# A change to a kernel

A Trainium2 kernel in Tile for eight cores. Each change is traced through the code before it is run; then its result is given, and at the end why.

## The inputs

From the reference program:

~~~python
kernel_name = 'mk_prb_d1_jaxref_r8_2f543c'
~~~

The reference program's inputs, by name, type and shape, before any split over the cores:

~~~text
L0_attn_hidden_states: bfloat16 [4, 512, 256]
L0_attn_Wq: bfloat16 [256, 4096]
L0_attn_Wk: bfloat16 [256, 512]
L0_attn_Wv: bfloat16 [256, 512]
L0_attn_Wo: bfloat16 [4096, 256]
L0_attn_q_norm_w: bfloat16 [128]
L0_attn_k_norm_w: bfloat16 [128]
L0_ffn_w_gating: bfloat16 [2, 256, 1024]
L0_ffn_w_linear: bfloat16 [1024, 256]
~~~

## The kernel

This version passes the check below.

~~~python
from contextlib import ExitStack
import ml_dtypes
import numpy as np
import concourse.tile as tile
from concourse import bass, mybir
from concourse.replica_groups import CoreAddress, get_dma_mask_from_physical, logical_to_physical_core_id
BF = mybir.dt.bfloat16
F32 = mybir.dt.float32
U16 = mybir.dt.uint16
I32 = mybir.dt.int32
ALU = mybir.AluOpType
ACTF = mybir.ActivationFunctionType
ET = mybir.EngineType
P = 128
NT = 4
EPS_LN = 1e-5
EPS_RMS = 1e-6
NARM = 256
GROUP = [list(range(8))]
LAG = 3
DEN_MAX = 1e20
def input_shard_spec():
    b = ("core_a", "core_b")
    return {
        "L0_attn_hidden_states": (b, None, None),
        "L0_attn_Wq": (None, "hbm"),
        "L0_attn_Wk": (None, "hbm"),
        "L0_attn_Wv": (None, "hbm"),
        "L0_attn_Wo": ("hbm", None),
        "L0_ffn_w_gating": (None, None, "hbm"),
        "L0_ffn_w_linear": ("hbm", None),
    }
def _rope():
    inv = (1.0 / 1000000.0 ** (np.arange(0, 128, 2, dtype=np.float32) / 128)).astype(np.float32)
    f = np.outer(np.arange(512, dtype=np.float32), inv).astype(np.float32)
    e = np.concatenate([f, f], -1).T
    s = np.sin(e)
    s[:64] *= -1
    return np.ascontiguousarray(np.stack([np.cos(e), s], 1).astype(ml_dtypes.bfloat16))
def _to_rank0(arm, rank):
    base = arm.logical - arm.logical % 8
    dst = logical_to_physical_core_id(base, arm.node_id_4)
    src = logical_to_physical_core_id(base + rank, arm.node_id_4)
    to = CoreAddress.from_physical(dst)
    return to.pnc, to.rid, get_dma_mask_from_physical(src, dst)
def kernel(tc: tile.TileContext, ins: dict, outs: list) -> None:
    nc = tc.nc
    out = outs[0]
    hid = ins["L0_attn_hidden_states"]
    V, S, G, T, SP = nc.vector, nc.scalar, nc.gpsimd, nc.tensor, nc.sync
    with ExitStack() as ctx:
        cctx = ExitStack()
        cst = ctx.enter_context(tc.tile_pool(name="cst", bufs=1))
        wk = ctx.enter_context(tc.tile_pool(name="wk", bufs=2))
        psQ = ctx.enter_context(tc.tile_pool(name="psQ", bufs=2, space=bass.MemoryType.PSUM))
        psB = ctx.enter_context(tc.tile_pool(name="psB", bufs=1, space=bass.MemoryType.PSUM))
        psS = ctx.enter_context(tc.tile_pool(name="psS", bufs=2, space=bass.MemoryType.PSUM))
        psO = ctx.enter_context(tc.tile_pool(name="psO", bufs=1, space=bass.MemoryType.PSUM))
        psT = ctx.enter_context(tc.tile_pool(name="psT", bufs=1, space=bass.MemoryType.PSUM))
        def c(shape, dt, name):
            return cst.tile(shape, dt, name=name)
        x_sb = c([P, NT, 256], BF, "x_sb")
        wk_sb = c([P, 2, 256], BF, "wk_sb")
        wv_sb = c([P, 2, 256], BF, "wv_sb")
        rp = c([P, 2, 512], BF, "rp")
        wrow = c([1, 2, 256], BF, "wrow")
        one = c([1, 1], BF, "one")
        wq_sb = c([P, 2, 2048], BF, "wq_sb")
        wg_sb = c([P, 4, 512], BF, "wg_sb")
        wl_sb = c([P, 4, 256], BF, "wl_sb")
        wo_sb = c([P, 16, 256], BF, "wo_sb")
        ident = c([P, P], BF, "ident")
        swp = c([P, P], BF, "swp")
        inv128 = c([P, 1], BF, "inv128")
        wf = c([P, 4], F32, "wf")
        epsc = c([P, 2], F32, "epsc")
        tabs = [c([P, 2, 512], BF, "tab0"), c([P, 2, 512], BF, "tab1")]
        xn32 = c([P, NT, 256], F32, "xn32")
        xnb = c([P, NT, 256], BF, "xnb")
        xm = c([P, NT, 256], BF, "xm")
        xq = c([P, NT, 256], BF, "xq")
        xT = c([P, 2, 512], BF, "xT")
        xqT = c([P, 2, 512], BF, "xqT")
        kf = c([P, 2, 512], BF, "kf")
        rk = c([P, 2, 4], F32, "rk")
        v1 = c([P, NT, 2, 130], BF, "v1")
        wgq = c([P, 4, 512], BF, "wgq")
        wgm = c([P, 4, 512], BF, "wgm")
        wlq = c([P, 1024], BF, "wlq")
        wlm = c([P, 1024], BF, "wlm")
        gl = c([P, 4, 512], BF, "gl")
        ab = c([P, 4, 512], BF, "ab")
        am = c([P, 4, 512], BF, "am")
        act = c([P, 4, 512], BF, "act")
        oT = c([P, 16, 512], BF, "oT")
        qfs = c([P, 16, 512], BF, "qfs")
        kfn = c([P, 2, 512], BF, "kfn")
        ok = c([P, 4], F32, "ok")
        okb = c([P, 1], BF, "okb")
        flag = c([1, 16], F32, "flag")
        flags = c([1, 8, 16], F32, "flags")
        flagi = c([1, 1], I32, "flagi")
        mine_all = c([P, NT, 256], BF, "mine_all")
        recs = c([P, 16, 4], F32, "recs")
        mines = {qt: c([P, 256], BF, f"mine{qt}") for qt in range(NT)}
        recvs = {qt: c([P, 8, 256], BF, f"recv{qt}") for qt in range(NT)}
        rope = nc.inline_tensor(_rope(), name="rope_table")
        def v3(a):
            return a.rearrange("p (j n) -> p j n", j=4)
        units = [dict(kind="k", g=g) for g in range(2)]
        for qt in range(NT - 1, -1, -1):
            for u4 in range(4):
                units.append(dict(kind="q", qt=qt, u4=u4, g=u4 // 2))
        NU = len(units)
        def get(i):
            return units[i] if 0 <= i < NU else None
        def pe_proj(u):
            ps = u["ps"] = psQ.tile([P, 512], F32, name="qps", tag="qps")
            if u["kind"] == "k":
                for k in range(2):
                    T.matmul(ps[:], wk_sb[:, k, u["g"] * P : (u["g"] + 1) * P], xT[:, k, :], start=(k == 0), stop=(k == 1))
            else:
                qt = u["qt"]
                for j in range(4):
                    h = u["u4"] * 4 + j
                    for k in range(2):
                        T.matmul(ps[:, j * P : (j + 1) * P], wq_sb[:, k, h * P : (h + 1) * P], xT[:, k, qt * P : (qt + 1) * P], start=(k == 0), stop=(k == 1))
        def act_evac(u):
            u["qb"] = wk.tile([P, 512], BF, name="qb", bufs=5)
            u["sq"] = wk.tile([P, 512], BF, name="sq", bufs=3)
            u["qs"] = wk.tile([P, 512], BF, name="qs", bufs=5)
            S.copy(out=u["qb"][:], in_=u["ps"][:])
            if u["kind"] == "q":
                S.activation(out=u["sq"][:], in_=u["ps"][:], func=ACTF.Square)
            else:
                G.tensor_tensor(out=u["sq"][:], in0=u["qb"][:], in1=u["qb"][:], op=ALU.mult)
            if u.get("pe_swap"):
                return
            SP.dma_start(out=u["qs"][0:64, :], in_=u["qb"][64:128, :])
            SP.dma_start(out=u["qs"][64:128, :], in_=u["qb"][0:64, :])
        def tab_of(u, i):
            if u["kind"] == "k":
                return v3(tabs[1][:, i, :])
            return tabs[0][:, i, u["qt"] * P : (u["qt"] + 1) * P].unsqueeze(1).to_broadcast([P, 4, P])
        def pe_swap(u):
            u["qs"] = psS.tile([P, 512], F32, name="qsp", tag="s")
            T.matmul(u["qs"][:], swp[:], u["qb"][:], start=True, stop=True)
        def pe_ssq(u):
            pool, tag = (psB, "ss") if u["kind"] == "q" else (psT, "tp")
            u["ss"] = pool.tile([P, 512], F32, name="ss" + u["kind"], tag=tag)
            for j in range(4):
                T.matmul(u["ss"][:, j : j + 1], u["sq"][:, j * P : (j + 1) * P], inv128[:], start=True, stop=True)
        def act_rsqrt(u):
            ln = wk.tile([P, 4], F32, name="ln")
            S.activation(out=ln[:], in_=u["ss"][:, 0:4], func=ACTF.Ln, bias=epsc[:, 0:1])
            if u["kind"] == "k":
                dst = rk[:, u["g"], :]
            else:
                u["rq"] = wk.tile([P, 4], BF, name="rq")
                dst = u["rq"][:]
            S.activation(out=dst, in_=ln[:], func=ACTF.Exp, scale=-0.5)
        def pe_bcast(u):
            for j in range(4):
                T.matmul(u["ss"][:, j * P : (j + 1) * P], u["rq"][:, j : j + 1].to_broadcast([P, P]), ident[:], start=True, stop=True)
        def dve_t(u):
            u["t"] = wk.tile([P, 512], BF, name="rt", bufs=4)
            V.tensor_tensor(out=v3(u["t"][:]), in0=v3(u["qb"][:]), in1=tab_of(u, 0), op=ALU.mult)
        def pool_u(u, eng=None):
            u["u"] = wk.tile([P, 512], BF, name="ru", bufs=4)
            (eng or G).tensor_tensor(out=v3(u["u"][:]), in0=v3(u["qs"][:]), in1=tab_of(u, 1), op=ALU.mult)
        def dve_fin(u, mid=None):
            if u["kind"] == "k":
                V.tensor_tensor(out=kf[:, u["g"], :], in0=u["t"][:], in1=u["u"][:], op=ALU.add)
                return
            V.tensor_tensor(out=u["t"][:], in0=u["t"][:], in1=u["u"][:], op=ALU.add)
            if mid:
                mid()
            u["qf"] = qfs[:, u["qt"] * 4 + u["u4"], :]
            V.tensor_tensor(out=u["qf"], in0=u["t"][:], in1=u["ss"][:], op=ALU.mult)
        def pe_s(u, kt):
            s = psS.tile([P, 512], F32, name="s", tag="s")
            u.setdefault("s", {})[kt] = s
            T.matmul(s[:], kf[:, u["g"], kt * P : (kt + 1) * P], u["qf"], start=True, stop=True)
        def act_exp(u, kt):
            pt = wk.tile([P, 512], BF, name=f"pt{kt}", tag=f"pt{kt}", bufs=3)
            u.setdefault("pt", {})[kt] = pt
            S.activation(out=pt[:], in_=u["s"][kt][:], func=ACTF.Exp, scale=rk[:, u["g"], kt : kt + 1])
        def pool_mask(u):
            pt = u["pt"][u["qt"]]
            G.affine_select(out=pt[:], in_=pt[:], compare_op=ALU.is_ge, fill=0.0, base=0, pattern=[[0, 4], [1, P]], channel_multiplier=-1)
        def pe_pv(u, b):
            if b == 0:
                u["o"] = psO.tile([P, 2, 512], F32, name="o", tag="o")
            qt = u["qt"]
            kts = kt_order(qt)[1:] + [qt]
            for j in (2 * b, 2 * b + 1):
                for i, kt in enumerate(kts):
                    T.matmul(u["o"][:, b, (j % 2) * 129 : (j % 2) * 129 + 129], u["pt"][kt][:, j * P : (j + 1) * P], v1[:, kt, u["g"], 0:129], start=(i == 0), stop=(i == qt))
        def kt_order(qt):
            return [qt] + list(range(qt))
        def dve_norm(u, mid=None):
            ov = u["o"][:, :, 0:258].rearrange("p b (j e) -> p b j e", j=2)
            rec = recs[:, u["qt"] * 4 + u["u4"], :].rearrange("p (b j o) -> p b j o", b=2, o=1)
            V.reciprocal(out=rec, in_=ov[:, :, :, 128:129])
            if mid:
                mid()
            u["on"] = wk.tile([P, 512], BF, name="on", bufs=3)
            V.tensor_tensor(out=u["on"][:].rearrange("p (b j d) -> p b j d", b=2, j=2), in0=ov[:, :, :, 0:128], in1=rec.to_broadcast([P, 2, 2, 128]), op=ALU.mult)
        def pe_tr(u):
            u["tp"] = psT.tile([P, 4, P], BF, name="tpo", tag="tp")
            for j in range(4):
                T.transpose(u["tp"][:, j, :], u["on"][:, j * P : (j + 1) * P], ident[:])
        def dve_ot(u):
            V.tensor_copy(out=oT[:, u["u4"] * 4 : u["u4"] * 4 + 4, u["qt"] * P : (u["qt"] + 1) * P], in_=u["tp"][:])
        def y_mm(y, qt, ffn_part, heads, start, stop):
            jobs = [(act[:, m, qt * P : (qt + 1) * P], wlq[:, m * 256 : (m + 1) * 256]) for m in range(4)] if ffn_part else []
            jobs += [(oT[:, h, qt * P : (qt + 1) * P], wo_sb[:, h, :]) for h in heads]
            for i, (l, r) in enumerate(jobs):
                T.matmul(y, l, r, start=start and i == 0, stop=stop and i == len(jobs) - 1)
        def y_evac(y, qt, first=True):
            if first:
                V.scalar_tensor_tensor(out=mines[qt][:], in0=x_sb[:, qt, :], scalar=0.5, in1=y, op0=ALU.mult, op1=ALU.add)
            else:
                V.tensor_tensor(out=mines[qt][:], in0=mines[qt][:], in1=y, op=ALU.add)
        def y_out(qt, ffn_part=True, heads=range(16), first=True):
            y = psT.tile([P, 256], F32, name="y", tag="tp")
            y_mm(y[:], qt, ffn_part, heads, True, True)
            y_evac(y[:], qt, first)
        def e4m3_m(m, src):
            V.tensor_scalar(m.bitcast(U16), src.bitcast(U16), 0x7F80, None, ALU.bitwise_and)
            V.tensor_scalar(m, m, 2.0**-6, 24.0, ALU.max, ALU.mult)
        def e4m3_r(dst, src, m):
            V.tensor_tensor(out=dst, in0=src, in1=m, op=ALU.add)
            V.tensor_tensor(out=dst, in0=dst, in1=m, op=ALU.subtract)
        bgq, pbgq = [], []
        def quant2(pairs, pool_sub):
            for dst, src, eb, m in pairs:
                bgq.append(lambda m=m, eb=eb: V.tensor_scalar(m.bitcast(U16), eb.bitcast(U16), 0x7F80, None, ALU.bitwise_and))
            for dst, src, eb, m in pairs:
                bgq.append(lambda m=m: V.tensor_scalar(m, m, 2.0**-6, 24.0, ALU.max, ALU.mult))
            for dst, src, eb, m in pairs:
                bgq.append(lambda dst=dst, src=src, m=m: V.tensor_tensor(out=dst, in0=src, in1=m, op=ALU.add))
                if pool_sub:
                    bgq[-1].then_pool = lambda dst=dst, m=m: G.tensor_tensor(out=dst, in0=dst, in1=m, op=ALU.subtract)
            for dst, src, eb, m in pairs:
                if not pool_sub:
                    bgq.append(lambda dst=dst, src=src, m=m: V.tensor_tensor(out=dst, in0=dst, in1=m, op=ALU.subtract))
        def pop(k=1):
            for _ in range(k):
                if bgq:
                    f = bgq.pop(0)
                    f()
                    if hasattr(f, "then_pool"):
                        pbgq.append(f.then_pool)
        def xq_tr():
            tp = psT.tile([P, NT, 2, P], BF, name="tpq", tag="tp")
            for t in range(NT):
                for k in range(2):
                    T.transpose(tp[:, t, k, :], xq[:, t, k * P : (k + 1) * P], ident[:])
            V.tensor_copy(out=xqT[:].rearrange("p k (t q) -> p t k q", t=NT), in_=tp[:])
        def ffn():
            S.preload_act_table_set("gelu_apprx_tanh_and_others")
            go = psO.tile([P, 2, 512], F32, name="go", tag="o")
            for mp in range(2):
                for mm in range(2):
                    m = mp * 2 + mm
                    gp = psS.tile([P, 512], F32, name="gp", tag="s")[:] if mp == 0 else go[:, mm, :]
                    for k in range(2):
                        T.matmul(gp, wgq[:, k, m * P : (m + 1) * P], xqT[:, k, :], start=(k == 0), stop=(k == 1))
                    S.activation(out=gl[:, m, :], in_=gp, func=ACTF.Gelu_apprx_tanh)
                for mm in range(2):
                    m = mp * 2 + mm
                    up = psQ.tile([P, 512], F32, name="up", tag="qps")
                    for k in range(2):
                        T.matmul(up[:], wgq[:, 2 + k, m * P : (m + 1) * P], xqT[:, k, :], start=(k == 0), stop=(k == 1))
                    V.tensor_tensor(out=ab[:, m, :], in0=gl[:, m, :], in1=up[:], op=ALU.mult)
            S.preload_act_table_set("natural_log_exp_and_others")
        def send(qt):
            for arm in tc.SwitchCoreId([ET.Pool], n=NARM):
                rank = arm.logical % 8
                if rank:
                    pnc, rid, mask = _to_rank0(arm, rank)
                    cc.remote_dma(recvs[qt][:, rank, :], mines[qt][:], remote_sem=cc.sems[qt], pid=pnc, routing_id=rid, dma_engine_mask=mask)
                else:
                    total = sum(_to_rank0(arm, r)[2].bit_count() for r in range(1, 8))
                    cc.wait_entry_barrier(synchronizes=[recvs[qt][:]])
                    cc.wait_inc(cc.sems[qt], total, acquire=[recvs[qt][:]])
        def check_dens():
            V.tensor_reduce(out=ok[:, 0:1], in_=recs[:].rearrange("p u j -> p (u j)"), op=ALU.max, axis=mybir.AxisListType.X)
            V.tensor_reduce(out=ok[:, 1:2], in_=recs[:].rearrange("p u j -> p (u j)"), op=ALU.min, axis=mybir.AxisListType.X)
            V.tensor_scalar(ok[:, 2:3], ok[:, 0:1], DEN_MAX, None, ALU.is_le)
            V.scalar_tensor_tensor(out=okb[:], in0=ok[:, 1:2], scalar=1.0 / DEN_MAX, in1=ok[:, 2:3], op0=ALU.is_ge, op1=ALU.mult)
            fp = psS.tile([P, 512], F32, name="fp", tag="s")
            T.matmul(fp[0:1, 0:1], okb[:], inv128[:], start=True, stop=True)
            V.tensor_scalar(flag[:], fp[0:1, 0:1].to_broadcast([1, 16]), -128.0, 128.0, ALU.mult, ALU.add)
            cc.remote_dma_broadcast_einops(flags[:], flag[:], remote_sem=cc.sems[NT], repeat="R p f -> S p R f")
        def final(qt, rc, own=True):
            rv = rc[qt][:].rearrange("p (b two) f -> p b two f", two=2)
            fin = wk.tile([P, 4, 256], BF, name="fin")
            if own:
                V.tensor_tensor(out=fin[:, 0, :], in0=mines[qt][:], in1=rc[qt][:, 1, :], op=ALU.add)
                V.tensor_tensor(out=fin[:, 1:4, :], in0=rv[:, 1:4, 0, :], in1=rv[:, 1:4, 1, :], op=ALU.add)
            else:
                V.tensor_tensor(out=fin[:], in0=rv[:, :, 0, :], in1=rv[:, :, 1, :], op=ALU.add)
            SP.dma_start(out=out[:, qt * P : (qt + 1) * P, :].rearrange("b p f -> p b f"), in_=fin[:])
        def fallback():
            for g in range(2):
                rkb = wk.tile([P, 4], BF, name="rkb")
                V.tensor_copy(out=rkb[:], in_=rk[:, g, :])
                bc = psB.tile([P, 512], F32, name="bc", tag="ss")
                for j in range(4):
                    T.matmul(bc[:, j * P : (j + 1) * P], rkb[:, j : j + 1].to_broadcast([P, P]), ident[:], start=True, stop=True)
                V.tensor_tensor(out=kfn[:, g, :], in0=kf[:, g, :], in1=bc[:], op=ALU.mult)
            qff = qfs[:].rearrange("p u n -> p (u n)")
            with tc.For_i(0, 8) as hh:
                for qt in range(NT):
                    for g in range(2):
                        nk = (qt + 1) * P
                        s = psS.tile([P, 512], F32, name="sfb", tag="s")
                        T.matmul(s[:, 0:nk], qff[:, bass.ds(hh * P + (qt * 2048 + g * 1024), P)], kfn[:, g, 0:nk], start=True, stop=True)
                        sf = wk.tile([P, 512], F32, name="sf")
                        V.tensor_copy(out=sf[:, 0:nk], in_=s[:, 0:nk])
                        G.affine_select(out=sf[:, nk - P : nk], in_=sf[:, nk - P : nk], compare_op=ALU.is_ge, fill=-3.0e38, base=0, pattern=[[-1, P]], channel_multiplier=1)
                        nm = wk.tile([P, 2], F32, name="nm")
                        V.tensor_reduce(out=nm[:, 0:1], in_=sf[:, 0:nk], op=ALU.max, axis=mybir.AxisListType.X)
                        V.tensor_scalar(nm[:, 1:2], nm[:, 0:1], -1.0, None, ALU.mult)
                        p = wk.tile([P, 512], BF, name="pfb")
                        S.activation(out=p[:, 0:nk], in_=sf[:, 0:nk], func=ACTF.Exp, bias=nm[:, 1:2])
                        tp = psT.tile([P, 4, P], BF, name="tfb", tag="tp")
                        for kt in range(qt + 1):
                            T.transpose(tp[:, kt, :], p[:, kt * P : (kt + 1) * P], ident[:])
                        pt = wk.tile([P, 4, P], BF, name="ptf")
                        V.tensor_copy(out=pt[:, 0 : qt + 1, :], in_=tp[:, 0 : qt + 1, :])
                        o = psO.tile([P, 2, 512], F32, name="ofb", tag="o")
                        for kt in range(qt + 1):
                            T.matmul(o[:, 0, 0:129], pt[:, kt, :], v1[:, kt, g, 0:129], start=(kt == 0), stop=(kt == qt))
                        rec = wk.tile([P, 1], F32, name="recf")
                        V.reciprocal(out=rec[:], in_=o[:, 0, 128:129])
                        on = wk.tile([P, P], BF, name="onf")
                        V.tensor_scalar(on[:], o[:, 0, 0:128], rec[:], None, ALU.mult)
                        to = psT.tile([P, P], BF, name="tof", tag="tp")
                        T.transpose(to[:], on[:], ident[:])
                        V.tensor_copy(out=oT[:, bass.ds(hh + g * 8, 1), qt * P : (qt + 1) * P], in_=to[:].unsqueeze(1))
            with tc.For_i(0, NT) as qi:
                y = psT.tile([P, 256], F32, name="yfb", tag="tp")
                for m in range(4):
                    T.matmul(y[:], act[:, m, bass.ds(qi * P, P)], wlq[:, m * 256 : (m + 1) * 256], start=(m == 0), stop=False)
                for h in range(16):
                    T.matmul(y[:], oT[:, h, bass.ds(qi * P, P)], wo_sb[:, h, :], start=False, stop=(h == 15))
                V.scalar_tensor_tensor(out=mine_all[:, bass.ds(qi, 1), :], in0=x_sb[:, bass.ds(qi, 1), :], scalar=0.5, in1=y[:].unsqueeze(1), op0=ALU.mult, op1=ALU.add)
            with tc.collective(replica_groups=GROUP, shared_outs=[recvs[q][:] for q in range(NT)], sems=NT) as cf:
                for qt in range(NT):
                    cf.remote_dma_broadcast_einops(recvs[qt][:], mine_all[:, qt, :], remote_sem=cf.sems[qt], repeat="R p f -> S p R f")
                for qt in range(NT):
                    cf.wait_inc(cf.sems[qt], 16, acquire=[recvs[qt][:]])
            for qt in range(NT):
                final(qt, recvs, own=False)
        with tc.manual_schedule(engines={ET.PE, ET.Activation, ET.DVE, ET.Pool, ET.SP}):
            xv = hid[0].rearrange("(t p) f -> p t f", p=P)
            wqv = ins["L0_attn_Wq"][:, :].rearrange("(c p) n -> p c n", p=P)
            SP.dma_start(out=x_sb[:, 0:2, :], in_=xv[:, 0:2, :])
            S.dma_start(out=x_sb[:, 2:4, :], in_=xv[:, 2:4, :])
            SP.dma_start(out=wk_sb[:], in_=ins["L0_attn_Wk"][:, :].rearrange("(c p) n -> p c n", p=P))
            for i, nm in enumerate(("L0_attn_q_norm_w", "L0_attn_k_norm_w")):
                w = ins[nm][:].rearrange("(o r d) -> o r d", o=1, r=1).to_broadcast([1, 2, P])
                S.dma_start(out=wrow[:, i, :].rearrange("o (r d) -> o r d", r=2), in_=w)
            S.preload_act_table_set("natural_log_exp_and_others")
            SP.dma_start(out=rp[:], in_=rope[:, :, :])
            for u4 in range(4):
                SP.dma_start(out=wq_sb[:, :, u4 * 512 : (u4 + 1) * 512], in_=wqv[:, :, u4 * 512 : (u4 + 1) * 512])
                if u4 == 0:
                    SP.dma_start(out=wv_sb[:], in_=ins["L0_attn_Wv"][:, :].rearrange("(c p) n -> p c n", p=P))
                if u4 == 1:
                    SP.dma_start(out=wg_sb[:], in_=ins["L0_ffn_w_gating"][:, :, :].rearrange("g (c p) n -> p (g c) n", p=P))
            V.memset(epsc[:, 0:1], EPS_RMS)
            V.memset(epsc[:, 1:2], EPS_LN)
            V.memset(one[:], 1.0)
            G.memset(ident[:], 0.0)
            G.affine_select(out=ident[:], in_=ident[:], compare_op=ALU.not_equal, fill=1.0, base=0, pattern=[[-1, P]], channel_multiplier=1)
            G.memset(inv128[:], 1.0 / 128.0)
            G.memset(v1[:, :, :, 128:130], 1.0)
            G.dma_start(out=wl_sb[:], in_=ins["L0_ffn_w_linear"][:, :].rearrange("(c p) n -> p c n", p=P))
            G.dma_start(out=wo_sb[:], in_=ins["L0_attn_Wo"][:, :].rearrange("(h p) n -> p h n", p=P))
            V.tensor_copy(out=swp[:, 0:64], in_=ident[:, 64:128])
            V.tensor_copy(out=swp[:, 64:128], in_=ident[:, 0:64])
            mv = c([P, NT, 2], F32, "mv")
            rs = c([P, NT], F32, "rs")
            rl = c([P, NT], F32, "rl")
            nmr = c([P, NT], F32, "nmr")
            sts = [wk.tile([P, 6], F32, name="st", bufs=4) for t in range(NT)]
            for t in range(NT):
                V.bn_stats(out=sts[t][:], in_=x_sb[:, t, :])
            for t in range(NT):
                V.bn_aggr(out=mv[:, t, :], in_=sts[t][:])
            S.activation(out=rl[:], in_=mv[:, :, 1], func=ACTF.Ln, bias=epsc[:, 1:2])
            S.activation(out=rs[:], in_=rl[:], func=ACTF.Exp, scale=-0.5)
            wps = psT.tile([P, 512], F32, name="wps", tag="tp")
            for i in range(2):
                for j in range(2):
                    T.matmul(wps[:, 2 * i + j : 2 * i + j + 1], wrow[:, i, 64 * j : 64 * j + P], one[:], start=True, stop=True)
            V.tensor_copy(out=wf[:, 0:2], in_=wps[:, 0:2])
            V.tensor_scalar(wf[:, 2:4], wps[:, 2:4], 128.0**-0.5, None, ALU.mult)
            V.scalar_tensor_tensor(out=nmr[:], in0=mv[:, :, 0], scalar=-1.0, in1=rs[:], op0=ALU.mult, op1=ALU.mult)
            for t in range(NT):
                V.tensor_scalar(xnb[:, t, :], x_sb[:, t, :], rs[:, t : t + 1], nmr[:, t : t + 1], ALU.mult, ALU.add)
            for j in range(2):
                S.activation(out=tabs[1][:, j, :], in_=rp[:, j, :], func=ACTF.Copy, scale=wf[:, 2 + j : 3 + j])
                G.tensor_scalar(tabs[0][:, j, :], rp[:, j, :], wf[:, j : j + 1], None, ALU.mult)
            for t, (pool, tag) in enumerate(((psT, "tp"), (psS, "s"), (psS, "s"), (psB, "ss"))):
                tp = pool.tile([P, 2, P], BF, name="tpx", tag=tag)
                for k in range(2):
                    T.transpose(tp[:, k, :], xnb[:, t, k * P : (k + 1) * P], ident[:])
                if t % 2 == 0:
                    V.tensor_copy(out=xT[:, :, t * P : (t + 1) * P], in_=tp[:])
                else:
                    S.copy(out=xT[:, :, t * P : (t + 1) * P], in_=tp[:])
            K0, K1, Q0, Q1, Q2 = units[:5]
            K0["pe_swap"] = Q0["pe_swap"] = True
            pe_proj(K0)
            pe_proj(Q0)
            act_evac(K0)
            act_evac(Q0)
            pe_swap(K0)
            dve_t(K0)
            pool_u(K0, V)
            dve_fin(K0)
            pe_proj(Q1)
            pe_swap(Q0)
            pe_ssq(Q0)
            act_rsqrt(Q0)
            dve_t(Q0)
            pool_u(Q0, V)
            pe_bcast(Q0)
            dve_fin(Q0)
            pe_ssq(K0)
            act_rsqrt(K0)
            act_evac(Q1)
            dve_t(Q1)
            vp = psO.tile([P, 2, 512], F32, name="vp", tag="o")
            for kt in range(4):
                for k in range(2):
                    T.matmul(vp[:, kt // 2, (kt % 2) * 256 : (kt % 2) * 256 + 256], xT[:, k, kt * P : (kt + 1) * P], wv_sb[:, k, :], start=(k == 0), stop=(k == 1))
            pe_proj(K1)
            pe_ssq(Q1)
            pe_proj(Q2)
            act_evac(K1)
            act_evac(Q2)
            for half in range(2):
                V.tensor_copy(out=v1[:, half * 2 : half * 2 + 2, :, 0:128], in_=vp[:, half, :].rearrange("p (t g d) -> p t g d", t=2, g=2))
            dve_t(K1)
            dve_t(Q2)
            def k1_rest():
                pool_u(K1, V)
                dve_fin(K1)
            def xn_f32(t):
                G.tensor_scalar(xn32[:, t, :], x_sb[:, t, :], rs[:, t : t + 1], nmr[:, t : t + 1], ALU.mult, ALU.add)
            for i in (0, 2):
                quant2([(xq[:, t, :], xn32[:, t, :], xnb[:, t, :], xm[:, t, :]) for t in (i, i + 1)], False)
            for i in (0, 2):
                quant2([(wgq[:, t, :], wg_sb[:, t, :], wg_sb[:, t, :], wgm[:, t, :]) for t in (i, i + 1)], True)
            wlf = wl_sb[:].rearrange("p a n -> p (a n)")
            halves = [slice(0, 512), slice(512, 1024)]
            XQ_AT, FFN_AT = 5, 7
            y_at = {
                6: [lambda: y_out(3, ffn_part=False)],
                10: [lambda: y_out(2, ffn_part=False)],
                13: [lambda: y_out(3, heads=(), first=False), lambda: y_out(2, heads=(), first=False)],
                14: [lambda: y_out(1)],
            }
            send_at = {14: [3, 2], 16: [1]}
            quota = {1: 4, 2: 4, 3: 4, 4: 4, 5: 4, 6: 4, 7: 4, 8: 5, 9: 5, 10: 5, 11: 5, 12: 5}
            NQ = NU - 2
            cc = None
            for n in range(NQ + 2):
                u = get(n + 2) if n < NQ else None
                uA = get(n + 2 + LAG) if n + 2 + LAG < NU else None
                uR = get(n + 4) if n + 4 < NU else None
                uB = get(n + 3) if n + 3 < NU else None
                uD = get(n + 1) if n + 1 >= 2 and n + 1 < NU else None
                uE = get(n) if n >= 2 and n < NU else None
                q = quota.get(n, 0)
                if n == 12:
                    cc = cctx.enter_context(tc.collective(replica_groups=GROUP, shared_outs=[r[:] for r in (*recvs.values(), flags)], sems=NT + 1))
                if n == 0:
                    pool_u(uB)
                if uB:
                    act_rsqrt(uB)
                kts = kt_order(u["qt"]) if u else []
                for kt in kts[:2]:
                    pe_s(u, kt)
                    act_exp(u, kt)
                    if kt == u["qt"]:
                        pool_mask(u)
                if uR:
                    pool_u(uR)
                if n < 4:
                    xn_f32(n)
                while pbgq:
                    pbgq.pop(0)()
                if 8 <= n < 12:
                    G.memset(recvs[n - 8][:].rearrange("p r f -> p (r f)").bitcast(F32), 0.0)
                if uA:
                    pe_proj(uA)
                    act_evac(uA)
                if n == 0:
                    pe_ssq(K1)
                    act_rsqrt(K1)
                if uB:
                    pe_bcast(uB)
                    dve_fin(uB, pop if q > 0 else None)
                    if q > 1:
                        pop()
                if uA:
                    dve_t(uA)
                for kt in kts[2:3]:
                    pe_s(u, kt)
                    act_exp(u, kt)
                if uD:
                    pe_pv(uD, 0)
                if uE:
                    pe_tr(uE)
                    dve_ot(uE)
                for kt in kts[3:]:
                    pe_s(u, kt)
                    act_exp(u, kt)
                if n == 0:
                    k1_rest()
                if uD:
                    pe_pv(uD, 1)
                    dve_norm(uD, pop if q > 2 else None)
                pop(max(0, q - 3))
                if uR:
                    pe_ssq(uR)
                if n == XQ_AT:
                    xq_tr()
                if n == FFN_AT:
                    pop(len(bgq))
                    while pbgq:
                        pbgq.pop(0)()
                    ffn()
                    quant2([(act[:, m, :], ab[:, m, :], ab[:, m, :], am[:, m, :]) for m in range(2)], False)
                    quant2([(act[:, m, :], ab[:, m, :], ab[:, m, :], am[:, m, :]) for m in range(2, 4)], False)
                    quant2([(wlq[:, h], wlf[:, h], wlf[:, h], wlm[:, h]) for h in halves], False)
                for f in y_at.get(n, []):
                    f()
                if n == 17:
                    final(3, recvs)
                    final(2, recvs)
                if n in send_at:
                    for qt in send_at[n]:
                        send(qt)
                if n == NQ:
                    yl = psQ.tile([P, 512], F32, name="yl", tag="qps")
                    y_mm(yl[:, 0:256], 0, True, range(12), True, False)
            check_dens()
            y_mm(yl[:, 0:256], 0, False, range(12, 16), False, True)
            y_evac(yl[:, 0:256], 0)
            send(0)
            for qt in (1, 0):
                final(qt, recvs)
            cc.wait_inc(cc.sems[NT], 16, acquire=[flags[:]])
            V.tensor_reduce(out=flagi[:], in_=flags[:].rearrange("o r f -> o (r f)"), op=ALU.max, axis=mybir.AxisListType.X)
        cctx.close()
        bad = nc.values_load(flagi[0:1, 0:1], min_val=0, max_val=P)
        with tc.If(bad > 0):
            fallback()
~~~

## The check

Each version is built for the chip and then run in the instruction-level simulator with its race detector on. The run must end, and the outputs must be finite and agree with the reference within bounds. A version can fail by a data race, a semaphore race, a deadlock, NaN or inf, wrong values, a read of memory that it has not written, or a refusal by the build. The simulator fills memory that was never written with NaN and refuses most reads of bytes that still belong to an earlier tile. Tile gives a tile its slot at its first write; tiles of one tag take their slots in the order in which the code first writes them, while other ready work may be reordered; a deadlock over slots is found when the kernel is built.

## Change 1, to the kernel above

~~~diff
--- before.py
+++ after.py
@@ -64,6 +64,7 @@
         wv_sb = c([P, 2, 256], BF, "wv_sb")
         rp = c([P, 2, 512], BF, "rp")
         wrow = c([1, 2, 256], BF, "wrow")
+        warm = c([P, 512], BF, "warm")
         one = c([1, 1], BF, "one")
         wq_sb = c([P, 2, 2048], BF, "wq_sb")
         wg_sb = c([P, 4, 512], BF, "wg_sb")
@@ -126,11 +127,11 @@
                     for k in range(2):
                         T.matmul(ps[:, j * P : (j + 1) * P], wq_sb[:, k, h * P : (h + 1) * P], xT[:, k, qt * P : (qt + 1) * P], start=(k == 0), stop=(k == 1))
         def act_evac(u):
-            u["qb"] = wk.tile([P, 512], BF, name="qb", bufs=5)
-            u["sq"] = wk.tile([P, 512], BF, name="sq", bufs=3)
-            u["qs"] = wk.tile([P, 512], BF, name="qs", bufs=5)
+            u["qb"] = wk.tile([P, 512], BF, name="qb", bufs=7)
+            u["sq"] = wk.tile([P, 512], BF, name="sq", bufs=4)
+            u["qs"] = wk.tile([P, 512], BF, name="qs", bufs=6)
             S.copy(out=u["qb"][:], in_=u["ps"][:])
-            if u["kind"] == "q":
+            if not u.get("pool_sq"):
                 S.activation(out=u["sq"][:], in_=u["ps"][:], func=ACTF.Square)
             else:
                 G.tensor_tensor(out=u["sq"][:], in0=u["qb"][:], in1=u["qb"][:], op=ALU.mult)
@@ -138,6 +139,12 @@
                 return
             SP.dma_start(out=u["qs"][0:64, :], in_=u["qb"][64:128, :])
             SP.dma_start(out=u["qs"][64:128, :], in_=u["qb"][0:64, :])
+        def tile_qb(u):
+            u["qb"] = wk.tile([P, 512], BF, name="qb", bufs=7)
+            return u["qb"][:]
+        def tile_sq(u):
+            u["sq"] = wk.tile([P, 512], BF, name="sq", bufs=4)
+            return u["sq"][:]
         def tab_of(u, i):
             if u["kind"] == "k":
                 return v3(tabs[1][:, i, :])
@@ -145,14 +152,16 @@
         def pe_swap(u):
             u["qs"] = psS.tile([P, 512], F32, name="qsp", tag="s")
             T.matmul(u["qs"][:], swp[:], u["qb"][:], start=True, stop=True)
-        def pe_ssq(u):
-            pool, tag = (psB, "ss") if u["kind"] == "q" else (psT, "tp")
-            u["ss"] = pool.tile([P, 512], F32, name="ss" + u["kind"], tag=tag)
+        def pe_ssq(u, host=None):
+            if host is None:
+                pool, tag = (psB, "ss") if u["kind"] == "q" else (psT, "tp")
+                host = pool.tile([P, 512], F32, name="ssx", tag=tag)[:]
+            u["sc"] = host[:, 300:304]
             for j in range(4):
-                T.matmul(u["ss"][:, j : j + 1], u["sq"][:, j * P : (j + 1) * P], inv128[:], start=True, stop=True)
+                T.matmul(u["sc"][:, j : j + 1], u["sq"][:, j * P : (j + 1) * P], inv128[:], start=True, stop=True)
         def act_rsqrt(u):
             ln = wk.tile([P, 4], F32, name="ln")
-            S.activation(out=ln[:], in_=u["ss"][:, 0:4], func=ACTF.Ln, bias=epsc[:, 0:1])
+            S.activation(out=ln[:], in_=u["sc"], func=ACTF.Ln, bias=epsc[:, 0:1])
             if u["kind"] == "k":
                 dst = rk[:, u["g"], :]
             else:
@@ -160,11 +169,12 @@
                 dst = u["rq"][:]
             S.activation(out=dst, in_=ln[:], func=ACTF.Exp, scale=-0.5)
         def pe_bcast(u):
+            u["ss"] = psB.tile([P, 512], F32, name="ss", tag="ss")
             for j in range(4):
                 T.matmul(u["ss"][:, j * P : (j + 1) * P], u["rq"][:, j : j + 1].to_broadcast([P, P]), ident[:], start=True, stop=True)
-        def dve_t(u):
-            u["t"] = wk.tile([P, 512], BF, name="rt", bufs=4)
-            V.tensor_tensor(out=v3(u["t"][:]), in0=v3(u["qb"][:]), in1=tab_of(u, 0), op=ALU.mult)
+        def dve_t(u, eng=None):
+            u["t"] = wk.tile([P, 512], BF, name="rt", bufs=6)
+            (eng or V).tensor_tensor(out=v3(u["t"][:]), in0=v3(u["qb"][:]), in1=tab_of(u, 0), op=ALU.mult)
         def pool_u(u, eng=None):
             u["u"] = wk.tile([P, 512], BF, name="ru", bufs=4)
             (eng or G).tensor_tensor(out=v3(u["u"][:]), in0=v3(u["qs"][:]), in1=tab_of(u, 1), op=ALU.mult)
@@ -180,11 +190,13 @@
         def pe_s(u, kt):
             s = psS.tile([P, 512], F32, name="s", tag="s")
             u.setdefault("s", {})[kt] = s
-            T.matmul(s[:], kf[:, u["g"], kt * P : (kt + 1) * P], u["qf"], start=True, stop=True)
+            ks = kfn if u.get("kn") else kf
+            T.matmul(s[:], ks[:, u["g"], kt * P : (kt + 1) * P], u["qf"], start=True, stop=True)
         def act_exp(u, kt):
             pt = wk.tile([P, 512], BF, name=f"pt{kt}", tag=f"pt{kt}", bufs=3)
             u.setdefault("pt", {})[kt] = pt
-            S.activation(out=pt[:], in_=u["s"][kt][:], func=ACTF.Exp, scale=rk[:, u["g"], kt : kt + 1])
+            sc = {} if u.get("kn") else dict(scale=rk[:, u["g"], kt : kt + 1])
+            S.activation(out=pt[:], in_=u["s"][kt][:], func=ACTF.Exp, **sc)
         def pool_mask(u):
             pt = u["pt"][u["qt"]]
             G.affine_select(out=pt[:], in_=pt[:], compare_op=ALU.is_ge, fill=0.0, base=0, pattern=[[0, 4], [1, P]], channel_multiplier=-1)
@@ -210,8 +222,8 @@
             u["tp"] = psT.tile([P, 4, P], BF, name="tpo", tag="tp")
             for j in range(4):
                 T.transpose(u["tp"][:, j, :], u["on"][:, j * P : (j + 1) * P], ident[:])
-        def dve_ot(u):
-            V.tensor_copy(out=oT[:, u["u4"] * 4 : u["u4"] * 4 + 4, u["qt"] * P : (u["qt"] + 1) * P], in_=u["tp"][:])
+        def dve_ot(u, act=False):
+            (S.copy if act else V.tensor_copy)(out=oT[:, u["u4"] * 4 : u["u4"] * 4 + 4, u["qt"] * P : (u["qt"] + 1) * P], in_=u["tp"][:])
         def y_mm(y, qt, ffn_part, heads, start, stop):
             jobs = [(act[:, m, qt * P : (qt + 1) * P], wlq[:, m * 256 : (m + 1) * 256]) for m in range(4)] if ffn_part else []
             jobs += [(oT[:, h, qt * P : (qt + 1) * P], wo_sb[:, h, :]) for h in heads]
@@ -223,7 +235,7 @@
             else:
                 V.tensor_tensor(out=mines[qt][:], in0=mines[qt][:], in1=y, op=ALU.add)
         def y_out(qt, ffn_part=True, heads=range(16), first=True):
-            y = psT.tile([P, 256], F32, name="y", tag="tp")
+            y = psQ.tile([P, 256], F32, name="y", tag="qps")
             y_mm(y[:], qt, ffn_part, heads, True, True)
             y_evac(y[:], qt, first)
         def e4m3_m(m, src):
@@ -303,14 +315,14 @@
             else:
                 V.tensor_tensor(out=fin[:], in0=rv[:, :, 0, :], in1=rv[:, :, 1, :], op=ALU.add)
             SP.dma_start(out=out[:, qt * P : (qt + 1) * P, :].rearrange("b p f -> p b f"), in_=fin[:])
+        def k_norm(g):
+            rkb = wk.tile([P, 4], BF, name="rkb")
+            V.tensor_copy(out=rkb[:], in_=rk[:, g, :])
+            bc = psB.tile([P, 512], F32, name="bc", tag="ss")
+            for j in range(4):
+                T.matmul(bc[:, j * P : (j + 1) * P], rkb[:, j : j + 1].to_broadcast([P, P]), ident[:], start=True, stop=True)
+            V.tensor_tensor(out=kfn[:, g, :], in0=kf[:, g, :], in1=bc[:], op=ALU.mult)
         def fallback():
-            for g in range(2):
-                rkb = wk.tile([P, 4], BF, name="rkb")
-                V.tensor_copy(out=rkb[:], in_=rk[:, g, :])
-                bc = psB.tile([P, 512], F32, name="bc", tag="ss")
-                for j in range(4):
-                    T.matmul(bc[:, j * P : (j + 1) * P], rkb[:, j : j + 1].to_broadcast([P, P]), ident[:], start=True, stop=True)
-                V.tensor_tensor(out=kfn[:, g, :], in0=kf[:, g, :], in1=bc[:], op=ALU.mult)
             qff = qfs[:].rearrange("p u n -> p (u n)")
             with tc.For_i(0, 8) as hh:
                 for qt in range(NT):
@@ -359,12 +371,12 @@
             xv = hid[0].rearrange("(t p) f -> p t f", p=P)
             wqv = ins["L0_attn_Wq"][:, :].rearrange("(c p) n -> p c n", p=P)
             SP.dma_start(out=x_sb[:, 0:2, :], in_=xv[:, 0:2, :])
-            S.dma_start(out=x_sb[:, 2:4, :], in_=xv[:, 2:4, :])
-            SP.dma_start(out=wk_sb[:], in_=ins["L0_attn_Wk"][:, :].rearrange("(c p) n -> p c n", p=P))
-            for i, nm in enumerate(("L0_attn_q_norm_w", "L0_attn_k_norm_w")):
+            for i, nm in ((1, "L0_attn_k_norm_w"), (0, "L0_attn_q_norm_w")):
                 w = ins[nm][:].rearrange("(o r d) -> o r d", o=1, r=1).to_broadcast([1, 2, P])
                 S.dma_start(out=wrow[:, i, :].rearrange("o (r d) -> o r d", r=2), in_=w)
+            SP.dma_start(out=x_sb[:, 2:4, :], in_=xv[:, 2:4, :])
             S.preload_act_table_set("natural_log_exp_and_others")
+            SP.dma_start(out=wk_sb[:], in_=ins["L0_attn_Wk"][:, :].rearrange("(c p) n -> p c n", p=P))
             SP.dma_start(out=rp[:], in_=rope[:, :, :])
             for u4 in range(4):
                 SP.dma_start(out=wq_sb[:, :, u4 * 512 : (u4 + 1) * 512], in_=wqv[:, :, u4 * 512 : (u4 + 1) * 512])
@@ -375,18 +387,24 @@
             V.memset(epsc[:, 0:1], EPS_RMS)
             V.memset(epsc[:, 1:2], EPS_LN)
             V.memset(one[:], 1.0)
+            V.memset(warm[:], 0.0)
             G.memset(ident[:], 0.0)
             G.affine_select(out=ident[:], in_=ident[:], compare_op=ALU.not_equal, fill=1.0, base=0, pattern=[[-1, P]], channel_multiplier=1)
             G.memset(inv128[:], 1.0 / 128.0)
             G.memset(v1[:, :, :, 128:130], 1.0)
+            for qt in range(2):
+                G.memset(recvs[qt][:].rearrange("p r f -> p (r f)").bitcast(F32), 0.0)
             G.dma_start(out=wl_sb[:], in_=ins["L0_ffn_w_linear"][:, :].rearrange("(c p) n -> p c n", p=P))
             G.dma_start(out=wo_sb[:], in_=ins["L0_attn_Wo"][:, :].rearrange("(h p) n -> p h n", p=P))
             V.tensor_copy(out=swp[:, 0:64], in_=ident[:, 64:128])
             V.tensor_copy(out=swp[:, 64:128], in_=ident[:, 0:64])
+            def warm_up(k):
+                wps = psO.tile([P, 2, 512], F32, name="wup", tag="o")
+                for i in range(k):
+                    T.matmul(wps[:, i % 2, :], warm[:, 0:P], warm[:], start=True, stop=True)
             mv = c([P, NT, 2], F32, "mv")
             rs = c([P, NT], F32, "rs")
             rl = c([P, NT], F32, "rl")
-            nmr = c([P, NT], F32, "nmr")
             sts = [wk.tile([P, 6], F32, name="st", bufs=4) for t in range(NT)]
             for t in range(NT):
                 V.bn_stats(out=sts[t][:], in_=x_sb[:, t, :])
@@ -394,48 +412,59 @@
                 V.bn_aggr(out=mv[:, t, :], in_=sts[t][:])
             S.activation(out=rl[:], in_=mv[:, :, 1], func=ACTF.Ln, bias=epsc[:, 1:2])
             S.activation(out=rs[:], in_=rl[:], func=ACTF.Exp, scale=-0.5)
+            warm_up(12)
             wps = psT.tile([P, 512], F32, name="wps", tag="tp")
-            for i in range(2):
+            for i in (1, 0):
                 for j in range(2):
                     T.matmul(wps[:, 2 * i + j : 2 * i + j + 1], wrow[:, i, 64 * j : 64 * j + P], one[:], start=True, stop=True)
-            V.tensor_copy(out=wf[:, 0:2], in_=wps[:, 0:2])
-            V.tensor_scalar(wf[:, 2:4], wps[:, 2:4], 128.0**-0.5, None, ALU.mult)
-            V.scalar_tensor_tensor(out=nmr[:], in0=mv[:, :, 0], scalar=-1.0, in1=rs[:], op0=ALU.mult, op1=ALU.mult)
             for t in range(NT):
-                V.tensor_scalar(xnb[:, t, :], x_sb[:, t, :], rs[:, t : t + 1], nmr[:, t : t + 1], ALU.mult, ALU.add)
-            for j in range(2):
-                S.activation(out=tabs[1][:, j, :], in_=rp[:, j, :], func=ACTF.Copy, scale=wf[:, 2 + j : 3 + j])
-                G.tensor_scalar(tabs[0][:, j, :], rp[:, j, :], wf[:, j : j + 1], None, ALU.mult)
+                V.tensor_scalar(xnb[:, t, :], x_sb[:, t, :], mv[:, t, 0:1], rs[:, t : t + 1], ALU.subtract, ALU.mult)
+                if t == 1:
+                    V.tensor_scalar(wf[:, 2:4], wps[:, 2:4], 128.0**-0.5, None, ALU.mult)
+                    V.tensor_copy(out=wf[:, 0:2], in_=wps[:, 0:2])
             for t, (pool, tag) in enumerate(((psT, "tp"), (psS, "s"), (psS, "s"), (psB, "ss"))):
                 tp = pool.tile([P, 2, P], BF, name="tpx", tag=tag)
                 for k in range(2):
                     T.transpose(tp[:, k, :], xnb[:, t, k * P : (k + 1) * P], ident[:])
-                if t % 2 == 0:
+                if t % 2:
                     V.tensor_copy(out=xT[:, :, t * P : (t + 1) * P], in_=tp[:])
                 else:
                     S.copy(out=xT[:, :, t * P : (t + 1) * P], in_=tp[:])
+            for j in range(2):
+                S.activation(out=tabs[1][:, j, :], in_=rp[:, j, :], func=ACTF.Copy, scale=wf[:, 2 + j : 3 + j])
+            def tabq(cs):
+                for j in range(2):
+                    G.tensor_scalar(tabs[0][:, j, cs], rp[:, j, cs], wf[:, j : j + 1], None, ALU.mult)
+            tabq(slice(384, 512))
             K0, K1, Q0, Q1, Q2 = units[:5]
             K0["pe_swap"] = Q0["pe_swap"] = True
+            K1["pool_sq"] = True
+            for u in units[5:9]:
+                u["pool_sq"] = True
+            for u in units[4:]:
+                u["kn"] = True
             pe_proj(K0)
             pe_proj(Q0)
-            act_evac(K0)
-            act_evac(Q0)
+            S.copy(out=tile_qb(K0), in_=K0["ps"][:])
+            S.copy(out=tile_qb(Q0), in_=Q0["ps"][:])
+            S.activation(out=tile_sq(Q0), in_=Q0["ps"][:], func=ACTF.Square)
             pe_swap(K0)
-            dve_t(K0)
+            dve_t(K0, G)
             pool_u(K0, V)
-            dve_fin(K0)
-            pe_proj(Q1)
             pe_swap(Q0)
             pe_ssq(Q0)
             act_rsqrt(Q0)
+            S.activation(out=tile_sq(K0), in_=K0["ps"][:], func=ACTF.Square)
+            pe_proj(Q1)
             dve_t(Q0)
+            dve_fin(K0)
             pool_u(Q0, V)
             pe_bcast(Q0)
             dve_fin(Q0)
             pe_ssq(K0)
             act_rsqrt(K0)
             act_evac(Q1)
-            dve_t(Q1)
+            tabq(slice(0, 384))
             vp = psO.tile([P, 2, 512], F32, name="vp", tag="o")
             for kt in range(4):
                 for k in range(2):
@@ -445,6 +474,7 @@
             pe_proj(Q2)
             act_evac(K1)
             act_evac(Q2)
+            dve_t(Q1)
             for half in range(2):
                 V.tensor_copy(out=v1[:, half * 2 : half * 2 + 2, :, 0:128], in_=vp[:, half, :].rearrange("p (t g d) -> p t g d", t=2, g=2))
             dve_t(K1)
@@ -453,27 +483,27 @@
                 pool_u(K1, V)
                 dve_fin(K1)
             def xn_f32(t):
-                G.tensor_scalar(xn32[:, t, :], x_sb[:, t, :], rs[:, t : t + 1], nmr[:, t : t + 1], ALU.mult, ALU.add)
-            for i in (0, 2):
-                quant2([(xq[:, t, :], xn32[:, t, :], xnb[:, t, :], xm[:, t, :]) for t in (i, i + 1)], False)
+                G.tensor_scalar(xn32[:, t, :], x_sb[:, t, :], mv[:, t, 0:1], rs[:, t : t + 1], ALU.subtract, ALU.mult)
+            xbg = lambda: [quant2([(xq[:, t, :], xn32[:, t, :], xnb[:, t, :], xm[:, t, :]) for t in (i, i + 1)], False) for i in (0, 2)]
             for i in (0, 2):
                 quant2([(wgq[:, t, :], wg_sb[:, t, :], wg_sb[:, t, :], wgm[:, t, :]) for t in (i, i + 1)], True)
+            xbg()
             wlf = wl_sb[:].rearrange("p a n -> p (a n)")
             halves = [slice(0, 512), slice(512, 1024)]
-            XQ_AT, FFN_AT = 5, 7
+            XQ_AT, FFN_AT = 8, 8
             y_at = {
                 6: [lambda: y_out(3, ffn_part=False)],
                 10: [lambda: y_out(2, ffn_part=False)],
-                13: [lambda: y_out(3, heads=(), first=False), lambda: y_out(2, heads=(), first=False)],
-                14: [lambda: y_out(1)],
+                13: [lambda: y_out(3, heads=(), first=False)],
+                14: [lambda: y_out(2, heads=(), first=False), lambda: y_out(1)],
             }
             send_at = {14: [3, 2], 16: [1]}
-            quota = {1: 4, 2: 4, 3: 4, 4: 4, 5: 4, 6: 4, 7: 4, 8: 5, 9: 5, 10: 5, 11: 5, 12: 5}
+            quota = {1: 3, 2: 4, 3: 4, 4: 4, 5: 4, 6: 5, 7: 5, 8: 4, 9: 6, 10: 6, 11: 6, 12: 6}
             NQ = NU - 2
             cc = None
             for n in range(NQ + 2):
                 u = get(n + 2) if n < NQ else None
-                uA = get(n + 2 + LAG) if n + 2 + LAG < NU else None
+                uAs = [get(i) for i in ([n + 5] if n < 4 else [9, 10] if n == 4 else [n + 6]) if i < NU]
                 uR = get(n + 4) if n + 4 < NU else None
                 uB = get(n + 3) if n + 3 < NU else None
                 uD = get(n + 1) if n + 1 >= 2 and n + 1 < NU else None
@@ -497,9 +527,9 @@
                     xn_f32(n)
                 while pbgq:
                     pbgq.pop(0)()
-                if 8 <= n < 12:
-                    G.memset(recvs[n - 8][:].rearrange("p r f -> p (r f)").bitcast(F32), 0.0)
-                if uA:
+                if 9 <= n < 11:
+                    G.memset(recvs[n - 7][:].rearrange("p r f -> p (r f)").bitcast(F32), 0.0)
+                for uA in uAs:
                     pe_proj(uA)
                     act_evac(uA)
                 if n == 0:
@@ -510,7 +540,7 @@
                     dve_fin(uB, pop if q > 0 else None)
                     if q > 1:
                         pop()
-                if uA:
+                for uA in uAs:
                     dve_t(uA)
                 for kt in kts[2:3]:
                     pe_s(u, kt)
@@ -519,18 +549,21 @@
                     pe_pv(uD, 0)
                 if uE:
                     pe_tr(uE)
-                    dve_ot(uE)
+                    dve_ot(uE, n >= 9)
                 for kt in kts[3:]:
                     pe_s(u, kt)
                     act_exp(u, kt)
                 if n == 0:
                     k1_rest()
+                if n == 1:
+                    k_norm(0)
+                    k_norm(1)
                 if uD:
                     pe_pv(uD, 1)
                     dve_norm(uD, pop if q > 2 else None)
                 pop(max(0, q - 3))
                 if uR:
-                    pe_ssq(uR)
+                    pe_ssq(uR, uD["o"][:, 0, :] if uD and n != FFN_AT else None)
                 if n == XQ_AT:
                     xq_tr()
                 if n == FFN_AT:
~~~

### Trace

1. The diff in order.
- `warm` [P,512] BF is added to `cst`.
- `act_evac`: `qb` 5→7, `sq` 3→4, `qs` 5→6 buffers; the square goes to Pool only under `pool_sq`. `tile_qb` and `tile_sq` share those tags.
- `pe_ssq`: results go to columns 300:304 of a host; `pe_bcast` makes its own psB tile. `dve_t` takes an engine; `rt` 4→6.
- `pe_s`/`act_exp`: under `kn` they use `kfn` without a scale. `k_norm` leaves `fallback`.
- `dve_ot` may use ACT; `y_out` moves from psT "tp" to psQ "qps".
- Prologue: DMA order, `recvs[0]` and `recvs[1]` memsets, `warm_up` in psO, `nmr` removed, `xnb` as subtract/multiply, `tabs[0]` in two pieces, K0/Q0 reordered.
- Loop: quotas, XQ_AT=8, FFN_AT=8, `uAs`, later memsets, `k_norm` at n=1, a hosted `pe_ssq`.

2. Does `uAs` cover every unit once? NU is 2+16=18. Trips n=0..3 take 5..8, n=4 takes 9 and 10, n=5..11 take 11..17, and n=12 asks for 18, dropped by `if i < NU`. `pool_u(uR)` takes unit n+4: at n=4 unit 8, evacuated at n=3; at n=5 unit 9, evacuated at n=4. `dve_fin(uB)` takes n+3, whose `t` and `u` both exist. Complete.

3. Slots in `wk`. `sq` is first written Q0, K0, Q1, K1, Q2, 5. Q2 reuses Q0's slot after `pe_ssq(Q0)`; unit 5 reuses K0's after `pe_ssq(K0)`; both precede in the code. At n=4 units 8, 9, 10 are live, and later n+4, n+5, n+6: three of four slots. `rt`: after `dve_fin` of 7 at n=4, units 8, 9, 10 are live; six slots suffice. `qb` finishes with the square, the two DMAs and `dve_t` of its own trip (prologue units excepted, but they are five). `qs` holds at most a few of six. No first write needs a release that comes later.

4. PSUM psQ. `pe_proj(Q1)` reuses Q0's slot, and K0's square now comes late. Can PE and ACT form a cycle? ACT issues copy K0, copy Q0, square Q0, `act_rsqrt(Q0)`, square K0. PE issues swap K0, swap Q0, `pe_ssq(Q0)`, then `pe_proj(Q1)`. The rsqrt needs only `pe_ssq(Q0)`, which is ahead of `pe_proj(Q1)`. No cycle. K1 then takes K0's slot and Q2 takes Q1's, after `act_evac(Q1)`. The `y` tiles are read by `y_evac` at once; `yl` comes at n=16, after the last projection at n=11 and the last `y` at n=14. Closed.

5. psB, one slot. `ssx` of Q0 is read by Ln before `pe_bcast(Q0)` makes `ss`. `pe_ssq(Q1)` follows `dve_fin(Q0)`; Q1's Ln and broadcast are at n=0. `pe_ssq(Q2)` ends n=0, Ln starts n=1, then the broadcast, `dve_fin` and both `bc` tiles, each read before the next is written. At n=8 `ssx` of unit 12 waits for n=9. Every reader precedes the following writer.

6. The hosted sums, psO, one slot of two banks. `pe_pv(uD,0)` writes columns 0..257 of bank 0; `pe_ssq(uR, uD["o"][:, 0, :] ...)` writes 300..303 with `start=True`. Could this destroy or collide with the attention output? The Trainium skill's PSUM page says that a starting matmul clears written-bits over the bank and not data, and all groups there are closed. `dve_norm` is traced first, and its reads overlap PE's write by bank within one tensor; Tile serializes two engines on such a bank, so PE waits for DVE. Ln at n+1 waits for PE. No collision.

7. Does the next `o` tile wait on something later? At n+1 `act_rsqrt(uB)` reads `sc` at the top of the trip, while `pe_pv(uD,0)` is further down. At n=7 the host is unit 8's tile, read at n=8 before unit 9's product. At n=8 `ffn()` takes the slot as `go` before n=9; a hosted sum would need its Ln at n=9, and a cycle would follow. The condition `n != FFN_AT` sends that one to psB. At n=13 unit 17 is hosted and read at n=14. Closed.

8. Do XQ_AT and FFN_AT both being 8 read unfinished `xq`? `xq_tr()` comes before `pop(len(bgq))`. The queue holds `wgq` 2×6=12 entries and `xq` 2×8=16, in all 28. Each trip pops exactly its quota, as `uB` and `uD` exist: 3+4·4+5+5=29 by the end of n=7. All `xq` entries are done. `wgq` entry 12 is popped at n=4, its Pool subtraction drained at n=5. `xn32` is written at n=0..3, and its first add is entry 17, at n=5.

9. After `ffn()` the queue holds 8+8+8=24. Trips 9..12 pop 6 each: 24. `y_out(3, heads=(), first=False)` at n=13 thus sees finished `act` and `wlq`. The count is exact. `send(3)` and `send(2)` at n=14 follow both additions.

10. `kfn`. `k_norm(0)` and `k_norm(1)` run at n=1; `rk` and `kf` of K1 are written at n=0 by `act_rsqrt(K1)` and `k1_rest()`. The first `kn` unit is 4, scored at n=2. Units 2 and 3 (g=0) use `kf` with the scale. The broadcast gives `rkb[n,j]` along columns n of block j, which is the key factor. `rk` is rounded to BF16, about 0.2 to 0.4 percent on a logit: small, though the bound is not printed. The fallback still finds `kfn` written.

11. Prologue data. `warm` is memset before use; `wup` is never read, and `vp` follows it on PE. `wf` is written at t=1, before `tabs` use; `wps` frees psT then, before the t=0 transposes. `tabs[0]` 384:512 serves qt=3; the remainder is written before unit 6. `(x-mean)*rs` equals the former affine form, and both pointer scalars are F32. `dve_t(K0, G)` and the Pool squares touch SBUF alone, as GpSimd requires. `recvs[2]` and `recvs[3]` are cleared at n=9 and 10, `cc` opens at n=12.

12. `S.copy` for `dve_ot` from n=9: ACT waits for `pe_tr`, which needs `on` from the previous trip. At n=16 unit 16's copy precedes `y_mm` of heads 0..11, and unit 17's precedes heads 12..15. Ordered by Tile.

13. Space: `wk` and `warm` grow about 7 KiB. A count of the large tiles gives roughly 190 KiB against 208 usable. Fits.

14. No fault was found. The riskiest access is the `sc` write into a live `o` bank; `act_rsqrt(uB)` before `pe_pv(uD, 0)`, and `n != FFN_AT`, close it. Residual doubt lies in rounding of `kfn` and in slot details. The forecast is a pass.

Verdict before the run: it passes the check (chance of passing: 90 in 100).

### Result

The version passed the check.

## Why change 1 passed

A near version deadlocked:

~~~text
concourse.bass_interp.DeadlockException: Deadlock detected!
Tile go_1126 (needed by I-1143, InstMatmult from kernel.py::281) is waiting for a slot of tag 'o' of pool 'psO' (bufs=1); all of that tag's slots are held by o_1089.
If the tiles on a line above must be live at the same time, raise bufs= for their tag or give some of them another tag.
Core 0, ins I-1144, InstMatmult from kernel.py::281 deadlocked waiting for instruction I-1143, InstMatmult from kernel.py::281 to start in instruction I-1144
Core 0, ins I-1145, InstActivation from kernel.py::282 deadlocked waiting for instruction I-1144, InstMatmult from kernel.py::281 to complete in instruction I-1145
[cut]
~~~

From that version to this one:

~~~diff
--- before.py
+++ after.py
@@ -499,5 +499,5 @@
             }
             send_at = {14: [3, 2], 16: [1]}
-            quota = {1: 3, 2: 4, 3: 4, 4: 4, 5: 4, 6: 5, 7: 5, 8: 4, 9: 5, 10: 5, 11: 5, 12: 5}
+            quota = {1: 3, 2: 4, 3: 4, 4: 4, 5: 4, 6: 5, 7: 5, 8: 4, 9: 6, 10: 6, 11: 6, 12: 6}
             NQ = NU - 2
             cc = None
@@ -564,5 +564,5 @@
                 pop(max(0, q - 3))
                 if uR:
-                    pe_ssq(uR, uD["o"][:, 0, :] if uD else None)
+                    pe_ssq(uR, uD["o"][:, 0, :] if uD and n != FFN_AT else None)
                 if n == XQ_AT:
                     xq_tr()
~~~

The place where this change could most easily break is the single `psO` slot at n=8. Under `pe_ssq(uR, uD["o"][:, 0, :] if uD and n != FFN_AT else None)`, a hosted sum sits in columns 300:304 of unit n+1's `o` tile, and the Ln in `act_rsqrt(uB)` reads it only in the next trip.

At n=8 the host would be unit 9's tile. `ffn()`, called later in the same trip, takes tag "o" for `go`. Its second pair of Gelus (mp=1) is traced before the n=9 Ln on the same ACT queue. The Ln holds the slot, the `go` matmuls need it, and those Gelus need the matmuls: a cycle. `n != FFN_AT` sends unit 12's sum to psB instead, where Ln and then `pe_bcast` follow at n=9.

The near version lacked that condition. Its `quota` also gave only 20 pops for the 24 entries in trips 9 to 12, so the last four `wlq` operations would never have run; that is a separate fault and has no part in the slot deadlock. Its message names `go_1126` waiting on tag 'o' held by `o_1089`, with I-1145 (an activation) behind I-1144 and I-1143. The message names neither the unit nor the reader, but the code does: unit 9's tile is the last one of tag "o" first written before `go`, and its only readers are those in `dve_norm`, issued before `ffn()`, and that Ln.

The rule comes from the message and the code: a tile's slot frees only after its last access, write or read, and here that access, the Ln, queues behind the Gelus that need the waiting `go` matmuls. The near version gave no program, so nothing reaches a chip.

The trace in hindsight. The forecast was right. Step 7 decided it: it found that a hosted sum at n=8 "would need its Ln at n=9, and a cycle would follow", and closed it with `n != FFN_AT`, which is the near version's deadlock. Recounted: 28 entries against 29 pops by n=7, 24 against 4·6 in trips 9 to 12, and 7 KiB of growth with a total near 190 KiB all hold. The pass settles, for the simulator, step 10's doubt over rounded `rk` (the bound is not printed) and step 13's space estimate.

To carry over. When a later-read result is parked in a live tile of a one-slot tag, find the next tile of that tag in each trip, the special trips included, and check that the parked read is issued before any instruction that waits for the new tile.
